# A change to a kernel

A Trainium2 kernel in raw Bass. Each change is traced through the code before it is run; then its result is given, and at the end why.

## The inputs

From the reference program:

~~~python
kernel_name = 'mk_xattn_ffn_d2_seqx_r4_8c0225'
~~~

The reference program's inputs, by name, type and shape:

~~~text
x: float32 [8, 256, 512]
ctx_512: float32 [8, 256, 128]
L0_xattn_Wq: float32 [512, 512]
L0_xattn_Wkv_expand: float32 [1024, 128]
L0_xattn_Wout: float32 [512, 512]
L0_ffn_W1: float32 [2048, 512]
L0_ffn_W2: float32 [512, 2048]
L1_xattn_Wq: float32 [2048, 512]
L1_xattn_w_kc_q: float32 [16, 128, 384]
L1_xattn_w_kc_kv: float32 [16, 128, 128]
L1_xattn_W_qr: float32 [16, 384, 64]
L1_xattn_W_kr: float32 [16, 128, 64]
L1_xattn_Wo: float32 [512, 2048]
L1_ffn_router_w: float32 [8, 512]
L1_ffn_down_w: float32 [8, 16, 512]
L1_ffn_up_w: float32 [8, 512, 16]
~~~

## The kernel

This version passes the check below. Parts that the changes do not touch are left out, as marked.

~~~python
from contextlib import ExitStack
import concourse.bass as bass
from concourse import mybir
F32 = mybir.dt.float32
F32R = mybir.dt.float32r
BF16 = mybir.dt.bfloat16
U32 = mybir.dt.uint32
U16 = mybir.dt.uint16
ALU = mybir.AluOpType
ACT = mybir.ActivationFunctionType
AX = mybir.AxisListType
P = 128
B, S, D = 8, 256, 512
TPB = S // P
TILES = B * TPB
DC = D // P
CTX = 128
DMA = 16
EPS = 1e-5
# ... lines 20 to 29 left out
    last = None
# ... lines 31 to 33 left out
        last = pe.matmul(out, lh, rh, start=False, stop=stop and n == len(pairs) - 1)
    return last
def f32(ap):
    return ap.bitcast(F32)
class Memory:
# ... lines 39 to 45 left out
    def sb(self, name, shape, dt=F32):
        return self.stack.enter_context(self.nc.sbuf_tensor(f"{self.phase}_{name}", shape, dt))
    def ps(self, name, shape, dt=F32):
        return self.stack.enter_context(self.nc.psum_tensor(f"{self.phase}_{name}", shape, dt))
    def sem(self, name):
        return self.stack.enter_context(self.nc.semaphore(f"{self.phase}_{name}"))
    def block(self):
        return self.nc.Block()
class Store:
    UNIT = 4 * 1024
    def __init__(self, nc, memory, units):
        self.nc, self.offset = nc, -(-nc.sbuf_base // 32) * 32
        memory.sb("store", [P, units * self.UNIT // 4])
    def place(self, name, start, shape, dt=F32):
        return self.nc.alloc_sbuf_tensor_at(name, shape, dt, offset=self.offset + start * self.UNIT)[:]
def tile_stats(dve, x_tile, stats, mean_var):
    dve.bn_stats(stats, x_tile)
    dve.drain()
    return dve.bn_aggr(mean_var, stats)
def inverse_deviations(nc, phase, mv, rstd, loads=(), scale=1.0):
    with Memory(nc, phase) as m:
# ... lines 67 to 70 left out
        with m.block() as block:
            @block.sync
            def _(sp):
                for dst, src, arrived in loads:
                    sp.dma_start(dst, src).then_inc(arrived, DMA)
            @block.vector
            def _(dve):
                dve.tensor_scalar(var[:, :], mv[:, :, 1], EPS, None, ALU.add).then_inc(var_ready, 1)
                dve.wait_ge(dev_ready, 1)
                dve.reciprocal(rstd[:, :], dev[:, :])
                dve.drain()
                dve.tensor_tensor(sq[:, :], rstd[:, :], rstd[:, :], ALU.mult)
                dve.drain()
                dve.tensor_tensor(sq[:, :], sq[:, :], var[:, :], ALU.mult)
                dve.drain()
                dve.tensor_scalar(sq[:, :], sq[:, :], -0.5 * scale, 1.5 * scale, ALU.mult, ALU.add)
                dve.drain()
                dve.tensor_tensor(rstd[:, :], rstd[:, :], sq[:, :], ALU.mult)
            @block.scalar
            def _(act):
# ... lines 91 to 97 left out
def pool_deviations(pool, mv, rstd, var, sq, power, tiles, scale=1.0):
    pool.tensor_scalar(var[:, :], mv[:, tiles, 1], EPS, None, ALU.add)
    pool.drain()
    pool.tensor_tensor(rstd[:, tiles], var[:, :], power[:, :], ALU.pow)
    pool.drain()
    pool.tensor_tensor(sq[:, :], rstd[:, tiles], rstd[:, tiles], ALU.mult)
    pool.drain()
    pool.tensor_tensor(sq[:, :], sq[:, :], var[:, :], ALU.mult)
    pool.drain()
    pool.tensor_scalar(sq[:, :], sq[:, :], -0.5 * scale, 1.5 * scale, ALU.mult, ALU.add)
    pool.drain()
    pool.tensor_tensor(rstd[:, tiles], rstd[:, tiles], sq[:, :], ALU.mult)
# ... lines 110 to 137 left out
                for part in (("TY", "TZ", "TX") if kind == "T" else (kind,)):
                    yield part, own, i
def layer0_attention(nc, io, X, mv, rstd, ident, identb, store, w1, w2, w_mean, early):
    SCALE = float(HD0) ** -0.5
    with Memory(nc, "a") as m:
        wq_h, wq_l, wo_h, wo_l = (store.place(name, at, [P, DC, D], F32R)
                                  for name, at in (("wq0_h", 8), ("wq0_l", 10), ("wo0_h", 14), ("wo0_l", 16)))
        wkv_h, wkv_l = store.place("wkv0_h", 12, [P, 2 * D], F32R), store.place("wkv0_l", 13, [P, 2 * D], F32R)
        mask = m.sb("mask", [P, 4, P], BF16)
        wq_raw, wo_raw = (store.place(name, at, [P, DC, D]) for name, at in (("wq0_raw", 0), ("wo0_raw", 3)))
        wkv_raw = store.place("wkv0_raw", 2, [P, 2 * D])
        var, sq, power = m.sb("var", [P, TPB]), m.sb("sq", [P, TPB]), m.sb("power", [P, TPB])
        first_stats = m.sb("first_stats", [P, TILES, 6])
        loads = [(0, 1), (1, 2)] + [(TPB * b, TPB * b + TPB) for b in range(1, B)]
        x_in, wq_in = [m.sem(f"x_in{i}") for i in range(len(loads))], [m.sem(f"wq_in{c}") for c in range(DC)]
        wkv_in, wo_in = [m.sem(f"wkv_in{i}") for i in range(2)], m.sem("wo_in")
# ... lines 154 to 160 stand in the diff
        ones, part, total, limit = (m.sb("ones", [P, P]), m.sb("part", [P, 2, 12]), m.sb("total", [P, 2]), m.sb("limit", [P, 2]))
        thrown = store.place("w_thrown", 25, [P, 2 * D], BF16)
        ones_ready, act_summed, w_summed, crossed, limit_ready, signed, quantised, restated = (
            m.sem(n) for n in ("ones_ready", "act_summed", "w_summed", "crossed", "limit_ready", "signed", "quantised", "restated"))
        def quantised_part(i, start, width):
            k, at = start // F, start % F
# ... lines 167 to 172 stand in the diff
        early_y_ready, early_quant, early_turned = m.sem("early_y_ready"), m.sem("early_quant"), m.sem("early_turned")
        yT_h = m.sb("yT_h0", [P, DC, S], F32R)[:], store.place("a_yT_h1", 19, [P, DC, S], F32R)
        yT_l = m.sb("yT_l0", [P, DC, S], F32R)[:], store.place("a_yT_l1", 20, [P, DC, S], F32R)
        ctx_raw = [m.sb(f"ctx_raw{i}", [P, S]) for i in range(2)]
        cT_h = [m.sb(f"cT_h{i}", [P, S], F32R) for i in range(2)]
        cT_l = [m.sb(f"cT_l{i}", [P, S], F32R) for i in range(2)]
        qk_h, qk_l = m.sb("qk_h", [P, 2, GROUPS, S], F32R), m.sb("qk_l", [P, 2, GROUPS, S], F32R)
        V = [store.place(f"V0_{i}", at, [P, TPB, D]) for i, at in enumerate((27, 18))]
        neg_max, sums, inv = (m.sb(n, [P, 2, 2, 2]) for n in ("neg_max", "sums", "inv"))
        probs = [m.sb(f"probs{i}", [P, 4, 3 * P]) for i in range(2)]
        pT = m.sb("pT", [P, 4, 3 * P])
        c_h, c_l = m.sb("c_h", [P, 4, S], F32R), m.sb("c_l", [P, 4, S], F32R)
        stats = m.sb("stats", [P, TPB, 6])
        s = m.ps("s", [P, 4, D])
        work = [m.ps(f"work{i}", [P, D]) for i in range(BANKS0)]
        ctx_in, ctx_hi, ctx_lo = m.sem("ctx_in"), m.sem("ctx_hi"), m.sem("ctx_lo")
        y_ready, y_turned, y_hi, y_lo = (m.sem(n) for n in ("y_ready", "y_turned", "y_hi", "y_lo"))
# ... lines 190 to 199 left out
        with m.block() as block:
            @block.sync
            def _(sp):
                x_tiles = io["x"].rearrange("(t p) d -> p t d", p=P)
                wq, wo = (io[name].rearrange("(c p) n -> p c n", p=P) for name in ("wq0", "wo0"))
                def load_x(i):
                    tiles = slice(*loads[i])
                    sp.dma_start(X[:, tiles, :], x_tiles[:, tiles, :]).then_inc(x_in[i], DMA)
                def load_context(b):
                    if b >= 2:
                        sp.wait_ge(ctx_lo, b - 1)
                    sp.dma_start(ctx_raw[b % 2][:, :], io["ctxT"][:, b * S:(b + 1) * S]).then_inc(ctx_in, DMA)
                def load_w2(k):
                    sp.wait_ge(quantised, 4 * (k + 1))
                    sp.dma_start(w_raw[1][:, k * F:(k + 1) * F].rearrange("p (c n) -> p c n", c=FC // CH), w_src[1][k]
                                 ).then_inc(w_in[1][k], DMA)
                load_x(0)
                load_x(1)
                sp.dma_start(ident[:, :], io["ident"]).then_inc(ident_in, DMA)
                for c in range(DC):
                    sp.dma_start(wq_raw[:, c, :], wq[:, c, :]).then_inc(wq_in[c], DMA)
                load_context(0)
                for i in range(2):
                    half = slice(i * D, (i + 1) * D)
                    sp.dma_start(wkv_raw[:, half], io["wkv0"][:, half]).then_inc(wkv_in[i], DMA)
                sp.dma_start(mask[:].bitcast(U16), io["mask"].rearrange("p (q k) -> p q k", q=4)).then_inc(mask_in, DMA)
                load_x(2)
                sp.wait_ge(ctx_in, DMA)
                load_context(1)
                for i in range(3, len(loads)):
                    load_x(i)
                sp.dma_start(wo_raw, wo).then_inc(wo_in, DMA)
                sp.wait_ge(ctx_in, 2 * DMA)
# ... lines 233 to 239 stand in the diff
                sp.wait_ge(wo_lo, DC)
                for k in range(CH):
                    sp.dma_start(w_raw[0][:, k * F:(k + 1) * F], w_src[0][:, k, :]).then_inc(w_in[0][k], DMA)
                for b in range(4, B):
                    sp.wait_ge(ctx_in, b * DMA)
                    load_context(b)
                    if b >= B - 2:
                        load_w2(b - (B - 2))
                load_w2(2)
                load_w2(3)
            @block.tensor
            def _(pe):
                def take_bank(piece):
                    if piece in held_by:
                        kind, b, i = held_by[piece]
                        slot = b * 4 + i
# ... lines 256 to 272 left out
                def scores(b, i):
# ... lines 274 to 277 left out
                        pe.wait_ge(mask_in, DMA)
                    if slot > 0:
                        pe.wait_ge(exped, 2 * slot)
                    for t, width in enumerate((P, S)):
                        out, tok, keys = slice(t * P, t * P + width), slice(t * P, (t + 1) * P), slice(0, width)
                        for n, (q, k) in enumerate(((qk_l, qk_h), (qk_h, qk_l), (qk_h, qk_h))):
                            for h in range(4):
                                rows = slice(32 * h, 32 * h + 32)
                                pe.matmul(s[:, h, out], q[rows, 0, i, tok], k[rows, 1, i, keys], start=t == 0 and n == 0,
                                          stop=False, tile_position=(32 * h, 0))
                    for q in range(4):
                        for h in range(4):
                            rows, tok = slice(32 * h, 32 * h + 32), slice(32 * q, 32 * q + 32)
                            last = pe.matmul(s[tok, h, 0:4 * P].rearrange("p (t k) -> p t k", t=2)[:, :, 0:P], identb[rows, rows],
                                             mask[rows, q, :].unsqueeze(1).broadcast_to([32, 2, P]), start=False, stop=True,
                                             tile_position=(32 * h, 32 * q))
                    last.then_inc(scored, 1)
# ... lines 295 to 301 stand in the diff
                        last = pe.transpose(out[:, c * P:(c + 1) * P], y[:, i, c * P:(c + 1) * P], ident[:, :])
                    last.then_inc(y_turned, 1)
                def project(b, i, out):
                    h, l, ch, cl = yT_h[b % 2], yT_l[b % 2], cT_h[b % 2], cT_l[b % 2]
# ... lines 306 to 312 stand in the diff
                    if i == 0:
                        pe.wait_ge(ctx_lo, b + 1)
                        if b == 0:
                            pe.wait_ge(k_lo, 1)
                    products(pe, out[:, S:2 * S], [(wkv_h[:, cols], wkv_l[:, cols], ch[:, :], cl[:, :])]).then_inc(projected, 1)
                def values(b, i, out):
                    pe.wait_ge(ctx_lo, b + 1)
                    if b == 0 and i == 0:
                        pe.wait_ge(v_lo, 1)
                    tok = slice(i * P, (i + 1) * P)
                    products(pe, out[:, :], [(cT_h[b % 2][:, tok], cT_l[b % 2][:, tok], wkv_h[:, D:2 * D], wkv_l[:, D:2 * D])]
                             ).then_inc(valued, 1)
                def turn_probs(kind, b, i, out):
                    slot = b * 4 + i
                    pe.wait_ge(normed, 2 * slot + (1 if kind == "TY" else 2))
                    if kind == "TX":
# ... lines 329 to 337 left out
                def weigh_values(b, i, out):
# ... lines 339 to 342 left out
                    for h in range(4):
                        head, rows = slice((4 * i + h) * HD0, (4 * i + h + 1) * HD0), slice(32 * h, 32 * h + 32)
# ... lines 345 to 347 left out
                    for h in range(4):
                        head, rows = slice((4 * i + h) * HD0, (4 * i + h + 1) * HD0), slice(32 * h, 32 * h + 32)
                        last = pe.matmul(out[rows, P:S], V[b % 2][:, 1, head], pT[:, h, S:S + P], start=False, stop=True,
                                         tile_position=(0, 32 * h))
                    last.then_inc(weighted, 1)
                def project_out(b, i, out):
                    if i == 0:
                        pe.wait_ge(c_lo, (b + 1) * 4)
                        if b == 0:
                            pe.wait_ge(wo_lo, DC)
                    tok = slice(i * P, (i + 1) * P)
                    products(pe, out[:, :], [(c_h[:, j, tok], c_l[:, j, tok], wo_h[:, j, :], wo_l[:, j, :])
                                             for j in range(4)]).then_inc(put_out, 1)
                def add_sums(i, out):
                    pe.wait_ge(ones_ready, 1)
                    pe.wait_ge(w_summed, i + 1)
                    pe.matmul(out[:, 0:1], ones[:, :], total[:, i:i + 1], start=True, stop=True).then_inc(crossed, 1)
                def turn_early_tokens(out):
                    pe.wait_ge(early_quant, 1)
                    for c in range(DC):
# ... lines 368 to 373 stand in the diff
                        continue
                    out = take_bank((kind, b, i))
                    if kind == "lnt":
                        turn_y(b, i, out)
                    elif kind == "proj":
                        project(b, i, out)
                    elif kind == "v":
                        values(b, i, out)
                    elif kind == "pv":
                        weigh_values(b, i, out)
                    elif kind == "out":
                        project_out(b, i, out)
                    elif kind == "mean":
                        add_sums(i, out)
                    elif kind == "xt":
                        turn_early_tokens(out)
# ... lines 390 to 392 left out
            def _(act):
# ... lines 394 to 404 left out
                def split_y(b, i):
                    if not b < B:
                        return
                    act.wait_ge(y_turned, b * TPB + i + 1)
# ... lines 409 to 417 left out
                def exponentials(b, i, pair, q):
# ... lines 419 to 423 left out
                    at = slice(q * P, (2 * q + 1) * P)
# ... lines 425 to 463 left out
                for c in range(DC):
                    act.wait_ge(wq_in[c], DMA)
                    act.activation(wq_h[:, c, :], wq_raw[:, c, :], ACT.Copy).then_inc(wq_hi, 1)
# ... lines 467 to 469 left out
                for i in range(2):
                    half = slice(i * D, (i + 1) * D)
# ... lines 472 to 538 left out
            def _(pool):
                def normalise_y(b, i):
                    if not b < B:
                        return
                    pool.wait_ge(y_turned, (b - 1) * TPB + i + 1)
                    tile = b * TPB + i
                    pool.tensor_scalar(y[:, i, :], X[:, tile, :], mv[:, tile, 0:1], rstd[:, tile:tile + 1],
                                       ALU.subtract, ALU.mult).then_inc(y_ready, 1)
                def normalise(b, i):
                    for pair in range(2):
                        pool.wait_ge(inverted, 2 * (b * 4 + i) + pair + 1)
                        for q in range(2):
                            p = probs[i % 2][:, 2 * pair:2 * pair + 2, q * P:(2 * q + 1) * P]
                            last = pool.tensor_tensor(p, p, inv[:, pair, q, :].unsqueeze(2).broadcast_to([P, 2, (q + 1) * P]),
                                                      ALU.mult)
                        last.then_inc(normed, 1)
                def split_wo(c):
# ... lines 556 to 562 stand in the diff
                    for i in range(TPB):
                        pool.tensor_scalar(y[:, i, :], X[:, i, :], mv[:, i, 0:1], rstd[:, i:i + 1], ALU.subtract, ALU.mult
                                           ).then_inc(early_y_ready, 1)
                def feed_forward_deviations(b):
                    pool.wait_ge(restated, b + 1)
# ... lines 568 to 577 stand in the diff
                normalise_y(1, 0)
                normalise_y(1, 1)
                for b in range(B):
                    normalise(b, 0)
                    if b == 0:
                        deviations(2)
                        normalise_y(2, 0)
                        normalise_y(2, 1)
                    normalise(b, 1)
                    if b == 0:
                        for c in range(DC):
                            split_wo(c)
                    if b + 3 < B:
                        deviations(b + 3)
                    if b > 0:
                        normalise_y(b + 3, 0)
# ... lines 594 to 605 left out
            def _(dve):
                def split_context(b):
# ... lines 608 to 610 left out
                    dve.tensor_tensor(cT_l[b % 2][:, :], ctx_raw[b % 2][:, :], f32(cT_h[b % 2][:, :]), ALU.subtract).then_inc(ctx_lo, 1)
                def split_y(b, i):
# ... lines 613 to 615 left out
                    tok, out = slice(i * P, (i + 1) * P), work[bank_of["lnt", b, i]]
                    dve.tensor_tensor(yT_l[b % 2][:, :, tok], out[:, :].rearrange("p (c t) -> p c t", c=DC),
                                      f32(yT_h[b % 2][:, :, tok]), ALU.subtract).then_inc(y_lo, 1)
                def split_proj(b, i):
# ... lines 620 to 623 left out
                    dve.tensor_tensor(qk_l[:, :, i, :], out[:, :].rearrange("p (a t) -> p a t", a=2), f32(qk_h[:, :, i, :]),
                                      ALU.subtract).then_inc(proj_lo, 1)
                def maxima(b, i, pair):
                    if pair == 0:
                        dve.wait_ge(scored, b * 4 + i + 1)
                    for q in range(2):
                        last = dve.tensor_reduce(neg_max[:, pair, q, :], s[:, 2 * pair:2 * pair + 2, q * P:(2 * q + 1) * P],
                                                 AX.X, ALU.max, negate=True)
# ... lines 632 to 647 left out
                def split_c(b, i):
# ... lines 649 to 651 left out
                    dve.tensor_tensor(c_l[:, i, :], work[bank_of["pv", b, i]][:, 0:S], f32(c_h[:, i, :]), ALU.subtract
# ... lines 653 to 658 left out
                def add_output(b, i):
# ... lines 660 to 662 left out
                    xt = X[:, b * TPB + i, :]
                    dve.tensor_tensor(xt, xt, work[bank_of["out", b, i]][:, :], ALU.add).then_inc(added, 1)
                def new_stats(b):
# ... lines 666 to 668 left out
                    for i in range(TPB):
                        dve.bn_stats(stats[:, i, :], X[:, b * TPB + i, :])
                    dve.drain()
                    for i in range(TPB):
                        last = dve.bn_aggr(mv[:, b * TPB + i, :], stats[:, i, :])
                    last.then_inc(restated, 1)
                def sum_weights(i, j):
                    if j % 4 == 0:
                        dve.wait_ge(w_in[i][2 + j // 4], DMA)
                    dve.tensor_reduce(part[:, i, 4 + j:5 + j], w_raw[i][:, (8 + j) * D:(9 + j) * D], AX.X, ALU.add,
                                      apply_absolute_value=True)
                    if j == 7:
                        dve.drain()
                        dve.wait_ge(act_summed, 4 * (i + 1))
                        dve.tensor_reduce(total[:, i:i + 1], part[:, i, :], AX.X, ALU.add).then_inc(w_summed, 1)
                def weight_limit(i):
                    dve.wait_ge(crossed, i + 1)
                    dve.tensor_scalar(w_mean[:, i:i + 1], work[bank_of["mean", 0, i]][:, 0:1], 1.0 / (F * D), 1e-5,
                                      ALU.mult, ALU.max)
                    dve.drain()
                    dve.tensor_scalar(limit[:, i:i + 1], w_mean[:, i:i + 1], 0.5, None, ALU.mult)
# ... lines 690 to 693 left out
                    dve.scalar_tensor_tensor(q, w_raw[i][:, j * D:(j + 1) * D], limit[:, i:i + 1], q, ALU.is_gt, ALU.min
                                             ).then_inc(quantised, 1)
                def weights_at(b, pos):
                    n = b * DVE_POS + pos
                    for i in range(2):
                        if 0 <= n - SUM_DVE[i] < 8:
                            sum_weights(i, n - SUM_DVE[i])
                        for j in range(16):
                            if n == quantise_at(i, j):
                                quantise(i, j)
                def first_statistics(i):
                    dve.wait_ge(x_in[i], DMA)
                    for tile in range(*loads[i]):
                        dve.bn_stats(first_stats[:, tile, :], X[:, tile, :])
                def measure(b):
                    dve.drain()
# ... lines 710 to 723 stand in the diff
                split_y(0, 1)
                split_context(0)
                dve.wait_ge(wkv_hi, 1)
                dve.tensor_tensor(wkv_l[:, 0:D], wkv_raw[:, 0:D], f32(wkv_h[:, 0:D]), ALU.subtract).then_inc(k_lo, 1)
                first_statistics(2)
                measure(1)
                split_proj(0, 0)
                first_statistics(3)
                measure(2)
                split_proj(0, 1)
                for b in range(B):
                    invert(b - 1, 3, 1)
                    copy_probs(b - 1, 2)
                    if b > 0:
                        split_proj(b, 3)
                    maxima(b, 0, 0)
# ... lines 740 to 750 left out
                    if b == 0:
# ... lines 752 to 758 left out
                        measure(3)
# ... lines 760 to 776 left out
                    if b == 0:
                        first_statistics(5)
                        measure(4)
# ... lines 780 to 791 left out
                    if b == 0:
                        first_statistics(6)
                        measure(5)
# ... lines 795 to 806 left out
                    if b == 0:
                        first_statistics(7)
                        measure(6)
                    if b == 1:
                        first_statistics(8)
                        measure(7)
                def quantise_early_tokens(i):
                    one = slice(i, i + 1)
                    dve.wait_ge(early_y_ready, i + 1)
                    dve.tensor_reduce(early_amax[:, one], y[:, i, :], AX.X, ALU.max, apply_absolute_value=True)
                    dve.drain()
                    dve.tensor_scalar(early_unit[:, one], early_amax[:, one], 1e-5, 1.0 / 127.0, ALU.max, ALU.mult)
                    dve.drain()
                    dve.reciprocal(early_scale[:, one], early_unit[:, one])
                    dve.tensor_scalar(early_s1[:, one], early_unit[:, one], w_mean[:, 0:1], None, ALU.mult)
                    dve.drain()
                    dve.tensor_scalar(early_yr, y[:, i, :], early_scale[:, one], MAGIC, ALU.mult, ALU.add)
                    dve.drain()
                    dve.tensor_scalar(early_xq[i], early_yr, -MAGIC, 127.0, ALU.add, ALU.min).then_inc(early_quant, 1)
# ... lines 826 to 834 left out
def layer0_feed_forward(nc, io, X, mv, rstd, identb, w1, w2, mean, early, ahead, ahead_in):
    with Memory(nc, "b") as m:
# ... lines 837 to 841 left out
        s2, var, sq, power = m.sb("s2", [P, 2]), m.sb("var", [P, TPB]), m.sb("sq", [P, TPB]), m.sb("power", [P, TPB])
# ... lines 843 to 865 left out
        with m.block() as block:
            @block.sync
            def _(sp):
                wq, kcq, wqr, kckv = ahead
                sp.dma_start(kcq, io["kcq"].rearrange("h (c p) k -> p h c k", p=P)).then_inc(ahead_in, DMA)
                sp.dma_start(wqr, io["wqr"].rearrange("h (c p) r -> p h c r", p=P)).then_inc(ahead_in, DMA)
                sp.dma_start(wq, io["wq1"].rearrange("(h k) d -> k h d", k=P)).then_inc(ahead_in, DMA)
                sp.dma_start(kckv, io["kckv"].rearrange("h k d -> k h d")).then_inc(ahead_in, DMA)
            @block.tensor
            def _(pe):
# ... lines 876 to 912 left out
            def _(act):
                def step(t, par):
# ... lines 915 to 924 left out
                    if has(t, 2):
                        for n in range(2):
                            act.wait_ge(upped, 2 * t + n + 5)
                            cols = slice(n * F // 2, (n + 1) * F // 2)
# ... lines 929 to 935 left out
            def _(pool):
                pool.memset(power[:, :], -0.5)
                for t in range(EARLY, TILES):
                    if t == TILES // 2:
                        pool.wait_ge(remeasured, 1)
                        pool_deviations(pool, mv, rstd, var, sq, power, slice(TILES - TPB, TILES))
                    after(pool, x_quant, t - 1 - EARLY)
                    pool.tensor_scalar(y[t % 2][:, :], X[:, t, :], mv[:, t, 0:1], rstd[:, t:t + 1], ALU.subtract, ALU.mult
                                       ).then_inc(y_ready, 1)
            @block.vector
            def _(dve):
                def scales(i):
                    dve.drain()
                    dve.tensor_scalar(unit[:, i:i + 1], amax[:, i:i + 1], 1e-5, 1.0 / 127.0, ALU.max, ALU.mult)
                    dve.drain()
                    return dve.reciprocal(q_scale[:, i:i + 1], unit[:, i:i + 1])
                def add_output(t, par):
                    dve.wait_ge(downed, t + 1)
                    xt = X[:, t, :]
                    dve.scalar_tensor_tensor(xt, down[:, :], s2[:, par:par + 1], xt, ALU.mult, ALU.add
                                             ).then_inc(added, 1)
                def scale_hidden(t, par):
                    dve.wait_ge(silued, 2 * t + 2)
                    dve.tensor_reduce(amax[:, 1:2], h[par][:, :], AX.X, ALU.max, apply_absolute_value=True)
                    scales(1).then_inc(h_scaled, 1)
                    dve.tensor_scalar(s2[:, par:par + 1], unit[:, 1:2], mean[:, 1:2], None, ALU.mult)
                def quantise_tokens(t, par):
# ... lines 963 to 965 left out
                    dve.tensor_reduce(amax[:, 0:1], y[par][:, :], AX.X, ALU.max, apply_absolute_value=True)
                    scales(0)
                    dve.tensor_scalar(s1[:, par:par + 1], unit[:, 0:1], mean[:, 0:1], None, ALU.mult)
                    dve.drain()
                    dve.tensor_scalar(yr[:, :], y[par][:, :], q_scale[:, 0:1], MAGIC, ALU.mult, ALU.add)
                    dve.drain()
                    dve.tensor_scalar(xq[par][:, :], yr[:, :], -MAGIC, 127.0, ALU.add, ALU.min).then_inc(x_quant, 1)
                def quantise_hidden(t):
                    dve.wait_ge(h_rounded, t + 1)
                    after(dve, h_turned, 2 * t)
                    dve.tensor_scalar(hq[:, :], hr[:, :], -MAGIC, 127.0, ALU.add, ALU.min).then_inc(h_quant, 1)
                def new_stats(t):
                    tile_stats(dve, X[:, t, :], stats[:, :], mv[:, t, :])
# ... lines 979 to 991 left out
                def measure_last_tiles():
                    for i in range(TPB):
                        dve.bn_stats(last_stats[:, i, :], X[:, TILES - TPB + i, :])
                    dve.drain()
                    for i in range(TPB):
                        last = dve.bn_aggr(mv[:, TILES - TPB + i, :], last_stats[:, i, :])
# ... lines 998 to 1003 left out
def score_weights(nc, A_h, A_l, ahead, ahead_in, ident, loads, kr, kr_h, kr_l, kr_in, tokens_and_context):
    with Memory(nc, "cw") as w:
        wq, kcq, wqr, _ = ahead
# ... lines 1007 to 1015 left out
        with w.block() as block:
            @block.sync
            def _(sp):
                for dst, src, arrived in loads[0]:
                    sp.dma_start(dst, src).then_inc(arrived, DMA)
                sp.wait_ge(midT_made, 2)
                for dst, src, arrived in loads[1]:
                    sp.dma_start(dst, src).then_inc(arrived, DMA)
            @block.gpsimd
            def _(pool):
                tokens_and_context(pool)
            @block.tensor
            def _(pe):
# ... lines 1029 to 1064 left out
            def _(act):
# ... lines 1066 to 1087 left out
            def _(dve):
                for n in range(2 * DC):
                    cols = slice(n // DC * D, (n // DC + 1) * D)
                    dve.wait_ge(A_hi, n + 1)
                    dve.tensor_tensor(A_l[:, n % DC, cols], turned[n % 4][:, :], f32(A_h[:, n % DC, cols]),
                                      ALU.subtract).then_inc(A_lo, 1)
                dve.wait_ge(kr_hi, 1)
                dve.tensor_tensor(kr_l[:, :], kr[:, :], f32(kr_h[:, :]), ALU.subtract)
def layer1_attention(nc, io, X, mv, rstd, ident, store, ahead, ahead_in, expert_raw, expert_in, first):
    with Memory(nc, "c") as m:
        A_h, A_l = (store.place(name, at, [P, DC, H1 * R1], F32R) for name, at in (("A_h", 21), ("A_l", 0)))
        VO_h, VO_l = (store.place(name, at, [P, H1, D], F32R) for name, at in (("VO_h", 4), ("VO_l", 12)))
        wo, wo_in = store.place("wo1", 12, [P, H1, D]), m.sem("wo_in")
# ... lines 1101 to 1107 left out
        def make_rope(pool, b, par):
            pool.wait_ge(ctx_in, (b + 1) * DMA)
            pool.tensor_tensor(ctx_raw[:], ctx_raw[:], table[:], ALU.mult)
            pool.drain()
            pool.tensor_tensor(ctx_sum[:], ctx_raw[:, 0:2, :], ctx_raw[:, 2:4, :], ALU.add)
# ... lines 1113 to 1115 left out
            pool.tensor_tensor(kv_l[par][:], ctx_sum[:], f32(kv_h[par][:]), ALU.subtract).then_inc(kv_ready, 1)
# ... lines 1117 to 1120 left out
        def tokens_and_context(pool):
            pool.memset(all_power[:, :], -0.5)
            pool.drain()
            pool_deviations(pool, mv, rstd, all_var, all_sq, all_power, slice(0, TILES))
            for t in range(TPB):
                pool.tensor_scalar(y[:, t, :], X[:, t, :], mv[:, t, 0:1], rstd[:, t:t + 1], ALU.subtract, ALU.mult
# ... lines 1127 to 1136 left out
        own = (slice(0, R1), slice(R1, P))
        neg_max, sums, inv = m.sb("neg_max", [P, 4]), m.sb("sums", [P, 4]), m.sb("inv", [P, 4])
        probs = [store.place(f"probs1_{i}", at, [P, 4, S]) for i, at in enumerate((20, 25))]
        pT_h, pT_l = m.sb("pT_h", [P, 2, 2 * S], F32R), m.sb("pT_l", [P, 2, 2 * S], F32R)
        c_h, c_l = (store.place(name, at, [P, 2 * S], F32R) for name, at in (("c1_h", 26), ("c1_l", 27)))
# ... lines 1142 to 1150 left out
        outed, added, measured = m.sem("outed"), m.sem("added"), m.sem("measured")
        first_y, first_yT_h, first_yT_l, wd_h, wd_l, wu_h, wu_l = first
# ... lines 1153 to 1164 left out
        def b_no(b, slot, what, last=False):
# ... lines 1166 to 1173 left out
        with m.block() as block:
            @block.sync
            def _(sp):
                for dst, name in zip(expert_raw, ("wd", "wu", "iota")):
                    src = io[name].rearrange("(c p) n -> p c n", p=P) if name == "wd" else io[name]
                    sp.dma_start(dst[:], src).then_inc(expert_in, DMA)
                for b in range(1, B):
                    sp.wait_ge(kv_ready, b)
                    sp.dma_start(ctx_raw[:], io["ctx1"][b:b + 1, :, :, :].rearrange("b p a s -> p (b a) s")
                                 ).then_inc(ctx_in, DMA)
            @block.gpsimd
            def _(pool):
# ... lines 1186 to 1189 left out
                def deviations(b):
                    pool.wait_ge(measured, b + 1)
                    pool_deviations(pool, mv, rstd, var, sq, all_power[:, 0:TPB], slice(b * TPB, b * TPB + TPB))
                for b in range(1, B):
                    rope(b)
                    if b >= 2:
                        deviations(b - 2)
                deviations(B - 2)
                def normalise_first(b):
                    for t in range(TPB):
                        tile = b * TPB + t
                        last = pool.tensor_scalar(first_y[b][:, t, :], X[:, tile, :], mv[:, tile, 0:1], rstd[:, tile:tile + 1],
                                                  ALU.subtract, ALU.mult)
                    last.then_inc(first_y_ready, 1)
                wd, wu, _ = expert_raw
                pool.wait_ge(a_made, a_no(B - 1, LASTP - 1, "proj") + 1)
                normalise_first(0)
                for i, cols in enumerate((slice(0, G + E), slice(G + E, S))):
                    pool.wait_ge(wd_hi, i + 1)
                    pool.tensor_tensor(wd_l[:, :, cols], wd[:, :, 0:cols.stop - cols.start], f32(wd_h[:, :, cols]), ALU.subtract)
                normalise_first(1)
                pool.wait_ge(wu_hi, 1)
                pool.tensor_tensor(wu_l, wu[:], f32(wu_h), ALU.subtract)
            @block.tensor
            def _(pe):
# ... lines 1215 to 1220 left out
                def project(par, p, n):
                    pe.wait_ge(a_free, n)
                    cols = slice(p * P, (p + 1) * P)
# ... lines 1224 to 1227 left out
                def scores(b, p, n_proj):
# ... lines 1229 to 1231 left out
                    k = slice(S, 2 * S)
                    for t in range(TPB):
                        q = slice(t * P, (t + 1) * P)
# ... lines 1235 to 1249 left out
                def attend(s, par, n):
                    pe.wait_ge(b_free, n)
                    for k in range(2):
                        pe.wait_ge(turn_lo, 2 * s + k + 1)
                        kv = slice(k * P, (k + 1) * P)
# ... lines 1255 to 1325 left out
            def _(act):
# ... lines 1327 to 1381 left out
                wd, wu, _ = expert_raw
# ... lines 1383 to 1393 left out
            def _(dve):
                def normalise_y(b):
                    for t in range(TPB):
                        tile = b * TPB + t
                        dve.tensor_scalar(y[:, t, :], X[:, tile, :], mv[:, tile, 0:1], rstd[:, tile:tile + 1],
                                          ALU.subtract, ALU.mult).then_inc(y_ready, 1)
                def split_y(t, n):
                    bank, hi, free = ((bank_a, a_hi, a_free), (bank_b, b_hi, b_free))[t]
                    dve.wait_ge(hi, n + 1)
                    cols = slice(t * P, (t + 1) * P)
                    dve.tensor_tensor(yT_l[:, :, cols], bank[:, :].rearrange("p (c t) -> p c t", c=DC), f32(yT_h[:, :, cols]),
                                      ALU.subtract).then_inc(free, 1)
                def split_proj(n):
                    dve.wait_ge(a_hi, n + 1)
                    dve.tensor_tensor(qk_l[:, :], bank_a[:, :], f32(qk_h[:, :]), ALU.subtract).then_inc(a_free, 1)
                def split_context(n):
                    dve.wait_ge(b_hi, n + 1)
                    dve.tensor_tensor(c_l[:, :], bank_b[:, :], f32(c_h[:, :]), ALU.subtract).then_inc(b_free, 1)
                def split_probs(s):
                    for k in range(2):
                        dve.wait_ge(turn_hi, 2 * s + k + 1)
                        dve.tensor_tensor(pT_l[:, k, :], turn[k][:, :], f32(pT_h[:, k, :]), ALU.subtract).then_inc(turn_lo, 1)
                def maxima(s):
                    for h in range(2):
                        dve.wait_ge(scored, 2 * s + h + 1)
                        dve.tensor_reduce(neg_max[:, 2 * h:2 * h + 2], score[h][:, :, :], AX.X, ALU.max, negate=True
                                          ).then_inc(maxed, 1)
                def normalise(s, p):
# ... lines 1422 to 1424 left out
                    for i in range(4):
                        last = dve.tensor_scalar(probs[p % 2][:, i, :], probs[p % 2][:, i, :], inv[:, i:i + 1], None, ALU.mult)
                    last.then_inc(normed, 1)
                def add_output(b):
                    for t in range(TPB):
                        xt = X[:, b * TPB + t, :]
                        dve.wait_ge(outed, b * TPB + t + 1)
                        dve.tensor_tensor(xt, xt, acc[t][:, :], ALU.add).then_inc(added, 1)
                def new_stats(b, t):
                    tile = b * TPB + t
                    tile_stats(dve, X[:, tile, :], stats[:, t, :], mv[:, tile, :])
                    if t == TPB - 1:
                        dve.drain().then_inc(measured, 1)
                def split_values(heads):
                    for h in heads:
                        dve.wait_ge(vo_hi, h + 1)
                        dve.tensor_tensor(VO_l[:, h, :], VO_BANKS[h][:, :], f32(VO_h[:, h, :]), ALU.subtract
# ... lines 1442 to 1475 left out
                for t in range(TPB):
                    dve.wait_ge(first_hi, t + 1)
                    dve.tensor_tensor(first_yT_l[:, t, :, :].rearrange("p c t -> p (c t)"),
                                      score[t][:].rearrange("p a s -> p (a s)"),
                                      f32(first_yT_h[:, t, :, :]).rearrange("p c t -> p (c t)"), ALU.subtract)
                split_context(b_no(B - 1, LASTP, "pv", True) + 1)
                add_output(B - 1)
def layer1_experts(nc, out_dram, X, mv, rstd, ident, iota, first):
    GE, WIDTH = G + E, 256
    UP = 3
    with Memory(nc, "d") as m:
        y, first_yT_h, first_yT_l, wd_h, wd_l, wu_h, wu_l = first
        two = lambda name, shape, dt=F32: [m.sb(f"{name}{i}", shape, dt) for i in range(2)]
        yT_h, yT_l = (first_yT_h, m.sb("yT_h1", [P, TPB, DC, P], F32R)), (first_yT_l, m.sb("yT_l1", [P, TPB, DC, P], F32R))
        last_stats, var, sq, power = (m.sb("last_stats", [P, TPB, 6]), m.sb("var", [P, TPB]), m.sb("sq", [P, TPB]),
                                      m.sb("power", [P, TPB]))
# ... lines 1492 to 1501 left out
        y_ready, turned, y_hi, y_lo, measured = (m.sem(n) for n in ("y_ready", "turned", "y_hi", "y_lo", "measured"))
# ... lines 1503 to 1506 left out
        def normalise_y(eng, b):
            for t in range(TPB):
                tile = b * TPB + t
                last = eng.tensor_scalar(y[b % 2][:, t, :], X[:, tile, :], mv[:, tile, 0:1], rstd[:, tile:tile + 1],
                                         ALU.subtract, ALU.mult)
            return last
        with m.block() as block:
            @block.sync
            def _(sp):
                dst = out_dram.rearrange("(t p) d -> p t d", p=P)
                for tile in range(TILES):
                    sp.wait_ge(added, tile + 1)
                    sp.dma_start(dst[:, tile, :], X[:, tile, :]).then_inc(stored, DMA)
                sp.wait_ge(stored, TILES * DMA)
            @block.tensor
            def _(pe):
# ... lines 1523 to 1530 left out
                def expert_out(b):
                    pe.wait_ge(g_lo, b + 1)
                    for t in range(TPB):
                        tile, tok = b * TPB + t, slice(t * P, (t + 1) * P)
# ... lines 1535 to 1563 left out
            def _(act):
# ... lines 1565 to 1595 left out
            def _(pool):
# ... lines 1597 to 1600 left out
                def apply_gates(b):
# ... lines 1602 to 1605 left out
                    pool.tensor_tensor(units, units, gates, ALU.mult).then_inc(g_ready, 1)
                pool.memset(power[:, :], -0.5)
                for s in steps:
# ... lines 1609 to 1612 left out
                    if s == 0:
                        pool.wait_ge(measured, 1)
                        pool_deviations(pool, mv, rstd, var, sq, power, slice(TILES - TPB, TILES))
            @block.vector
            def _(dve):
                def choose(b):
# ... lines 1619 to 1626 left out
                    dve.tensor_scalar(neg_max[b % 2][:, :], top[:, :, 0], -1.0, None, ALU.mult).then_inc(maxed, 1)
# ... lines 1628 to 1635 left out
                    dve.tensor_tensor(mask[b % 2][:], chosen[:, :, 0, :], chosen[:, :, 1, :], ALU.add)
                def gates(b):
# ... lines 1638 to 1641 left out
                    dve.tensor_tensor(gate[b % 2][:], mask[b % 2][:], w[:], ALU.mult)
                    dve.drain()
                    dve.tensor_tensor(gate[b % 2][:], gate[b % 2][:], total[:, :].unsqueeze(2).broadcast_to([P, TPB, E]),
                                      ALU.mult).then_inc(gated, 1)
                for t in range(TPB):
                    dve.bn_stats(last_stats[:, t, :], X[:, TILES - TPB + t, :])
                dve.drain()
                for t in range(TPB):
                    last = dve.bn_aggr(mv[:, TILES - TPB + t, :], last_stats[:, t, :])
                last.then_inc(measured, 1)
                for s in steps:
                    if 1 <= s + 2 < B:
                        b = s + 2
                        dve.wait_ge(y_hi, b)
                        dve.tensor_tensor(yT_l[b % 2][:], turn[:], f32(yT_h[b % 2][:]), ALU.subtract).then_inc(y_lo, 1)
# ... lines 1657 to 1660 left out
                    if 0 <= s - 1 < B:
                        for tile in range((s - 1) * TPB, s * TPB):
                            dve.wait_ge(upped, tile + 1)
                            dve.tensor_tensor(X[:, tile, :], X[:, tile, :], up[tile % UP][:, :], ALU.add).then_inc(added, 1)
                    if 0 <= s < B:
                        dve.wait_ge(g_hi, s + 1)
                        dve.tensor_tensor(g_l[s % 2][:, :], turn_g[:, 0:TPB * P], f32(g_h[s % 2][:, :]), ALU.subtract
                                          ).then_inc(g_lo, 1)
def program(nc, io, out):
    with Memory(nc, "g") as g:
        X = g.sb("x", [P, TILES, D])
        mv = g.sb("mean_var", [P, TILES, 2])
        rstd = g.sb("rstd", [P, TILES])
        ident = g.sb("ident", [P, P])
        identb = g.sb("identb", [P, P], BF16)
        store = Store(nc, g, 28)
        w1 = store.place("w1", 21, [P, DC, F], BF16)
        w2 = [store.place(f"w2_{k}", at, [P, FC // CH, D], BF16) for k, at in enumerate((25, 0, 1, 2))]
        w_mean = g.sb("w_mean", [P, 2])
        ahead = (store.place("wq1", 4, [P, H1, D]), store.place("kcq", 12, [P, H1, 3, P]),
                 store.place("wqr", 18, [P, H1, 3, R1]), store.place("kckv", 26, [P, H1, CTX]))
        ahead_in = g.sem("ahead_in")
        early = ([store.place(f"early_xq{i}", 3, [P, 3, D], BF16)[:, i, :] for i in range(TPB)],
                 store.place("early_xqT", 3, [P, 3, DC, P], BF16)[:, 2, :, :], g.sb("early_s1", [P, TPB]))
        expert_raw = (g.sb("wd", [P, DC, G + E]), g.sb("wu", [P, D]), g.sb("iota", [P, E]))
        expert_in = g.sem("expert_in")
        layer0_attention(nc, io, X, mv, rstd, ident, identb, store, w1, w2, w_mean, early)
        layer0_feed_forward(nc, io, X, mv, rstd, identb, w1, w2, w_mean, early, ahead, ahead_in)
        first = ([store.place(f"d_y{i}", 21 + i, [P, TPB, D]) for i in range(2)],
                 store.place("d_yT_h0", 1, [P, TPB, DC, P], F32R), store.place("d_yT_l0", 2, [P, TPB, DC, P], F32R),
                 store.place("d_wd_h", 23, [P, DC, S], F32R), store.place("d_wd_l", 24, [P, DC, S], F32R),
                 store.place("d_wu_h", 0, [P, D], F32R), store.place("d_wu_l", 3, [P, D], F32R))
        layer1_attention(nc, io, X, mv, rstd, ident, store, ahead, ahead_in, expert_raw, expert_in, first)
        layer1_experts(nc, out, X, mv, rstd, ident, expert_raw[2], first)
# ... lines 1695 to 1743 left out
~~~

## The check

Each version is built for the chip and then run in the instruction-level simulator with its race detector on. The run must end, and the outputs must be finite and agree with the reference within bounds. A version can fail by a data race, a semaphore race, a deadlock, NaN or inf, wrong values, a read of memory that it has not written, or a refusal by the build. The simulator fills memory that was never written with NaN and refuses most reads of bytes that still belong to an earlier tile. The race detector takes semaphore waits and drains, with what follows from them, as order. Queue order serves between TensorE's matmuls and transposes, except in the row-tile case below; on another engine it does not order a compute instruction's write after an earlier compute instruction's read, whatever the distance. It also counts as data races, when nothing orders them, two engines on one PSUM bank and 32-partition quadrant, reads included; two matmuls from different row tiles of one tiling mode into one bank and quadrant; and two Pool instructions in which different Q7 cores both read or both write the same 16 partitions, the cores being counted from each operand's start partition. A wait on an engine's compute instruction covers its earlier compute instructions. Most reads of SBUF or PSUM bytes last written under another tensor's name are refused, padding included.

## Change 1, to the kernel above

~~~diff
--- before.py
+++ after.py
@@ -154,7 +154,9 @@
         ident_in, mask_in, identb_made = m.sem("ident_in"), m.sem("mask_in"), m.sem("identb_made")
         wq_hi, wq_lo, wkv_hi, k_lo, v_lo, wo_hi, wo_lo = (
             m.sem(n) for n in ("wq_hi", "wq_lo", "wkv_hi", "k_lo", "v_lo", "wo_hi", "wo_lo"))
-        measured, rstd0_ready, y0_ready = m.sem("measured"), m.sem("rstd0_ready"), m.sem("y0_ready")
+        measured, wq_lo_pool, y0_ready = m.sem("measured"), m.sem("wq_lo_pool"), m.sem("y0_ready")
+        first_var, first_sq = m.sb("first_var", [P, TPB]), m.sb("first_sq", [P, TPB])
+        first_var_ready, first_root_ready = m.sem("first_var_ready"), m.sem("first_root_ready")
         w_raw = [store.place(f"w{i + 1}_raw", 0, [P, CH * F]) for i in range(2)]
         w_src = (io["w1"].rearrange("(c p) n -> p c n", p=P), io["w2"].rearrange("(k c p) n -> k p c n", p=P, k=CH))
         w_in = [[m.sem(f"w{i + 1}_in{k}") for k in range(CH)] for i in range(2)]
@@ -167,6 +169,7 @@
             flat = w1[:, k, :] if i == 0 else w2[k].rearrange("p c n -> p (c n)")
             return flat[:, at:at + width]
         y = store.place("y0", 26, [P, TPB, D])
+        blank, blanked = store.place("blank", 5, [P, S], BF16), m.sem("blanked")
         early_xq, early_xqT, early_s1 = early
         early_yr = store.place("early_yr", 27, [P, D])
         early_amax, early_unit, early_scale = (m.sb(n, [P, TPB]) for n in ("early_amax", "early_unit", "early_scale"))
@@ -233,7 +236,9 @@
                 load_context(2)
                 sp.wait_ge(ctx_in, 3 * DMA)
                 load_context(3)
-                sp.wait_ge(wq_lo, DC)
+                sp.wait_ge(wq_lo, DC // 2)
+                sp.wait_ge(wq_lo_pool, DC // 2)
+                sp.wait_ge(y_turned, 1)
                 sp.wait_ge(k_lo, 1)
                 sp.wait_ge(v_lo, 1)
                 sp.wait_ge(mask_in, DMA)
@@ -295,7 +300,7 @@
                 def turn_y(b, i, out):
                     if b == 0:
                         pe.wait_ge(ident_in, DMA)
-                        pe.wait_ge(y0_ready, 1)
+                        pe.wait_ge(y0_ready, i + 1)
                     else:
                         pe.wait_ge(y_ready, (b - 1) * TPB + i + 1)
                     for c in range(DC):
@@ -306,7 +311,8 @@
                     if i == 0:
                         pe.wait_ge(y_lo, (b + 1) * TPB)
                         if b == 0:
-                            pe.wait_ge(wq_lo, DC)
+                            pe.wait_ge(wq_lo, DC // 2)
+                            pe.wait_ge(wq_lo_pool, DC // 2)
                     cols = slice(i * P, (i + 1) * P)
                     products(pe, out[:, 0:S], [(wq_h[:, c, cols], wq_l[:, c, cols], h[:, c, :], l[:, c, :])
                                                for c in range(DC)])
@@ -368,6 +374,11 @@
                         last = pe.transpose(out[:, 0:D // 2].bitcast(BF16)[:, c * P:(c + 1) * P], early_xq[0][:, c * P:(c + 1) * P],
                                             identb[:, :])
                     last.then_inc(early_turned, 1)
+                def keep_busy(n):
+                    for _ in range(n):
+                        pe.matmul(s[:, 0, 0:S], blank[:, 0:P], blank[:, :], start=True, stop=True)
+                pe.wait_ge(blanked, 1)
+                keep_busy(36)
                 for kind, b, i in steps:
                     if kind == "S":
                         scores(b, i)
@@ -556,7 +567,7 @@
                     pool.wait_ge(wo_hi, c + 1)
                     pool.tensor_tensor(wo_l[:, c, :], wo_raw[:, c, :], f32(wo_h[:, c, :]), ALU.subtract).then_inc(wo_lo, 1)
                 def deviations(b):
-                    pool.wait_ge(measured, b + 1)
+                    pool.wait_ge(measured, b)
                     return pool_deviations(pool, mv, rstd, var, sq, power, slice(b * TPB, b * TPB + TPB), SCALE)
                 def early_tokens():
                     pool.wait_ge(y_turned, TILES)
@@ -568,10 +579,14 @@
                     pool_deviations(pool, mv, rstd, var, sq, power, slice(b * TPB, b * TPB + TPB))
                 pool.memset(power[:, :], -0.5)
                 pool.memset(ones[:, :], 1.0).then_inc(ones_ready, 1)
-                deviations(0).then_inc(rstd0_ready, 1)
-                pool.wait_ge(y0_ready, 1)
+                pool.drain()
+                pool.wait_ge(first_var_ready, 1)
+                pool.tensor_tensor(rstd[:, 0:TPB], first_var[:, :], power[:, :], ALU.pow).then_inc(first_root_ready, 1)
                 pool.wait_ge(ident_in, DMA)
                 pool.tensor_copy(identb[:, :], ident[:, :]).then_inc(identb_made, 1)
+                for c in range(DC // 2, DC):
+                    pool.wait_ge(wq_hi, c + 1)
+                    pool.tensor_tensor(wq_l[:, c, :], wq_raw[:, c, :], f32(wq_h[:, c, :]), ALU.subtract).then_inc(wq_lo_pool, 1)
                 pool.wait_ge(wkv_hi, 2)
                 pool.tensor_tensor(wkv_l[:, D:2 * D], wkv_raw[:, D:2 * D], f32(wkv_h[:, D:2 * D]), ALU.subtract).then_inc(v_lo, 1)
                 deviations(1)
@@ -710,14 +725,28 @@
                     for tile in range(b * TPB, b * TPB + TPB):
                         dve.bn_aggr(mv[:, tile, :], first_stats[:, tile, :])
                     dve.drain().then_inc(measured, 1)
+                dve.memset(blank[:, :], 0.0).then_inc(blanked, 1)
                 first_statistics(0)
                 first_statistics(1)
-                measure(0)
-                dve.wait_ge(rstd0_ready, 1)
+                dve.drain()
+                for tile in range(TPB):
+                    dve.bn_aggr(mv[:, tile, :], first_stats[:, tile, :])
+                dve.drain()
+                first = slice(0, TPB)
+                dve.tensor_scalar(first_var[:, :], mv[:, first, 1], EPS, None, ALU.add).then_inc(first_var_ready, 1)
+                dve.wait_ge(first_root_ready, 1)
+                dve.tensor_tensor(first_sq[:, :], rstd[:, first], rstd[:, first], ALU.mult)
+                dve.drain()
+                dve.tensor_tensor(first_sq[:, :], first_sq[:, :], first_var[:, :], ALU.mult)
+                dve.drain()
+                dve.tensor_scalar(first_sq[:, :], first_sq[:, :], -0.5 * SCALE, 1.5 * SCALE, ALU.mult, ALU.add)
+                dve.drain()
+                dve.tensor_tensor(rstd[:, first], rstd[:, first], first_sq[:, :], ALU.mult)
+                dve.drain()
                 for i in range(TPB):
-                    last = dve.tensor_scalar(y[:, i, :], X[:, i, :], mv[:, i, 0:1], rstd[:, i:i + 1], ALU.subtract, ALU.mult)
-                last.then_inc(y0_ready, 1)
-                for c in range(DC):
+                    dve.tensor_scalar(y[:, i, :], X[:, i, :], mv[:, i, 0:1], rstd[:, i:i + 1], ALU.subtract, ALU.mult
+                                      ).then_inc(y0_ready, 1)
+                for c in range(DC // 2):
                     dve.wait_ge(wq_hi, c + 1)
                     dve.tensor_tensor(wq_l[:, c, :], wq_raw[:, c, :], f32(wq_h[:, c, :]), ALU.subtract).then_inc(wq_lo, 1)
                 split_y(0, 0)
~~~

### Trace

1. The hunks, in order.
- Semaphores: `rstd0_ready` goes; `wq_lo_pool`, `first_var_ready`, `first_root_ready` come, with SBUF `first_var` and `first_sq`, [128, 2] fp32.
- `blank` is placed at store unit 5, [128, 256] BF16, with semaphore `blanked`.
- SP: `wq_lo` 4 becomes `wq_lo` 2 plus `wq_lo_pool` 2, plus `y_turned` 1.
- PE `turn_y`: `y0_ready` 1 becomes `i + 1`. `project`: the same split of `wq_lo`.
- PE: 36 matmuls on `blank` into `s[:, 0, 0:S]` before `steps`.
- Pool: `deviations` waits `measured >= b`; the first root is one `pow`; chunks 2 and 3 of `wq_l` move here.
- DVE: memset of `blank`; statistics, Newton step and `y` for batch 0; `wq_l` chunks 0 and 1.

2. Space. The growth is two 8-byte tensors, 64 bytes if padded to 32. The printed tensors add up as follows, taking GROUPS as 4 and G+E as about 136, whose definitions are not printed. Global: X 32768, mv 128, rstd 64, ident 512, identb 256, store 114688, `w_mean` and `early_s1` 64, wd 2176, wu 2048, iota 32, giving 152736. Phase a: mask 1024, small ones about 1248, yT 8192, contexts 6144, qk 16384, the three maxima/sum arrays 96, probs 12288, pT 6144, c 8192, stats 64, giving 59776. The total is about 212512, and 212576 with the growth, against about 208 KiB. It is close, and left-out lines may hold further tensors, so the sum cannot be completed. The printed lines show no overflow. `blank` takes no new space, as it lies inside the store.

3. Who else owns unit 5? `w1` is [P, 4, F] BF16 at 21 and `w2_0` sits at 25, which fits F = 2048. Phase a holds `wq_raw` in units 0-1, `wkv_raw` in 2, `wo_raw` in 3-4 and `wq_h` in 8-9. The only printed overlap is `w_raw`, 32 KiB in units 0-7, whose chunk k=2 covers units 4-5. The bytes read by PE were last written under the name `blank` by `dve.memset(blank[:, :], 0.0)`, all 256 columns, before `pe.wait_ge(blanked, 1)`. The name check is satisfied.

4. Can the DMA into `w_raw[0]` chunk 2 overtake PE's reads of `blank`? SP now has `sp.wait_ge(y_turned, 1)` ahead of the `w_raw[0]` loop. `y_turned` is raised by the last transpose of `turn_y`, which PE issues after the 36 matmuls. The check states that a wait on an engine's compute instruction covers its earlier compute instructions. The DVE memset is covered too, because PE waited for `blanked`. Reads and write are both ordered before the DMA.

5. Are the 36 matmuls legal? The stationary operand is 128x128 BF16, the moving one 128x256, and the output 256 fp32 columns, 1 KiB of the 2 KiB bank `s[:, 0]`. The Trainium skill's PSUM page allows up to 512 columns in one bank. Each has `start=True`, so no old value enters, and zeros give zeros. The writes repeat on one bank from one array position, so queue order serves.

6. Does `s` bank 0 clash with `scores(0, 0)`, which uses row tiles at `(32 * h, 0)`? Head 0 writes bank 0 from a 32-row tile, while `keep_busy` uses the whole array, which is another tiling mode. The wait before the first scores is in left-out lines 274-277. The q and k operands that scores reads come from `qk_h`/`qk_l`, and `qk_l` comes from DVE reading PE's `project` output, issued after `keep_busy`. DVE and ACT read `s` only after `scored`. For has_written bits, scores opens each head's bank with `start=t == 0 and n == 0` on a 128-partition output, and on the skill's PSUM page this clears all four quadrants of the bank. The old bits do not survive.

7. Batch 0 statistics. DVE runs `first_statistics(0)` and `(1)` (tiles 0 and 1), then drain, two `bn_aggr`, drain, then `first_var` with inc. Pool has memset `power`, memset `ones`, `pool.drain()`, wait `first_var_ready` 1, `pow` into `rstd[:, 0:2]`, inc. DVE waits `first_root_ready` 1. Its own write of `first_var` is visible by then, since Pool waited on it. The next three operations each have a drain between, and so does the in-place `rstd` product before the `y` writes. The formula is r*(1.5 - 0.5*r*r*var)*SCALE, as in `pool_deviations(..., SCALE)`. Pool's write to `rstd` precedes all DVE accesses. No race and no change of value.

8. Is `pow` with `power` legal on Pool? The same operation with the same [128, 2] shapes stands in `pool_deviations`. All operands are SBUF and start at partition 0, so each Q7 core works on its own 16 partitions.

9. Count of `measured`. `measure(0)` is gone. `measure(1)` brings it to 1, and `deviations(1)` waits 1. `measure(2)` brings 2 for `deviations(2)`, and `measure(7)` brings 7 for `deviations(7)`. Each wait still needs exactly its own batch. `mv[:, 0:2]` is next rewritten by `new_stats(0)`, behind many waits and drains on DVE, and Pool no longer reads its first value.

10. `y`. DVE increments `y0_ready` for i = 0 and i = 1. `turn_y(0, 0)` waits 1 and `turn_y(0, 1)` waits 2, each the instruction that wrote `y[:, i, :]`. Does removing `pool.wait_ge(y0_ready, 1)` expose `normalise_y(1, i)` writing `y`? It waits `y_turned >= i + 1`, which PE raises after reading and after its `y0_ready` wait, so both the DVE write and the PE read come first. `deviations(1)` writes `rstd[:, 2:4]`, other bytes. `feed_forward_deviations(0)` rewrites columns 0-1 only after `restated` 1, long after DVE's use of them.

11. `wq_l`. DVE handles c = 0, 1 after `wq_hi` 1, 2; Pool handles c = 2, 3 after `wq_hi` 3, 4. ACT raised `wq_hi` after `wq_in[c]`, so `wq_raw` has landed. The two engines write different chunks. The counts end at 2 and 2, and each semaphore has one printed producer. `project(0, 0)` waits for both before reading all four. SP waits for both before overwriting `wq_raw`; ACT's reads are covered through `wq_hi` 4. The F32R output on Pool has the form of the existing `wkv_l` line.

12. Deadlock. SP issues x, ident and wq without a wait. DVE needs x, then Pool's root. Pool needs `first_var_ready`, ident, and `wq_hi` 4. ACT's wq loop waits only for `wq_in`. PE needs `blanked`, which DVE gives first, then ident and `y0_ready`. SP's `y_turned` 1 depends on x, ident and these engines, all fed earlier by SP. Pool reaches `v_lo` and `deviations(1)` without needing PE's project, and DVE reaches `measure(1)` after `split_y(0, 1)`, which needs only transposes and ACT. No cycle shows. Semaphores grow by a net three.

13. Weighing. No fault follows from the printed lines. The riskiest new access is `blank` inside the region of `w_raw`, closed by `sp.wait_ge(y_turned, 1)`. The residual risk is the unseen lines and the thin space sum of step 2. The forecast is a pass.

Verdict before the run: it passes the check (chance of passing: 90 in 100).

### Result

The version passed the check.

## Why change 1 passed

A near version failed with a data race:

~~~text
RaceCondition: Single-core race (core 0)
READ(a_power) without proper synchronization with prior op WRITE(a_power) which is Pool instruction #5, but this READ is only synchronized with Pool instructions through #4.
Prior Instruction I-4129 :  PL Memset out=[dt.float32@a_power_set:[[2, 128], [1, 2]]] mode=Const constant=3204448256 
Current Instruction I-4132 :  PL TensorTensor wait:S[a_first_var_ready]>=1 out=[dt.float32@g_rstd_set:[[16, 128], [1, 2]]] in=[dt.float32@a_first_var_set:[[2, 128], [1, 2]], dt.float32@a_power_set:[[2, 128], [1, 2]]] op=AluOpType.pow  update:S[a_first_root_ready]++1
~~~

From that version to this one:

~~~diff
--- before.py
+++ after.py
@@ -580,4 +580,5 @@
                 pool.memset(power[:, :], -0.5)
                 pool.memset(ones[:, :], 1.0).then_inc(ones_ready, 1)
+                pool.drain()
                 pool.wait_ge(first_var_ready, 1)
                 pool.tensor_tensor(rstd[:, 0:TPB], first_var[:, :], power[:, :], ALU.pow).then_inc(first_root_ready, 1)
~~~

The change could most easily have broken at `power`. In the old code `deviations(0)` went through `pool_deviations`, whose first `pool.drain()` stands between `pool.memset(power[:, :], -0.5)` and the `ALU.pow` that reads `power`. The change drops that call and issues the `pow` directly, so the inherited drain goes with it. The new `pool.drain()` after the memset of `ones` replaces it.

The near version lacks only that line. Its message names the pair: the Pool Memset of `a_power` (I-4129) and the Pool TensorTensor `pow` reading `a_power` (I-4132), "only synchronized with Pool instructions through #4", while the memset is #5. The wait `S[a_first_var_ready]>=1` cannot help, because DVE raises that semaphore without having waited on Pool's memset.

The deciding rule comes from the check and the message: semaphore waits and drains order accesses, while Pool's queue order does not make an earlier write safe to read.

The other new risk, `blank` inside the `w_raw` region, is held by `sp.wait_ge(y_turned, 1)`, since the transposes follow PE's reads of `blank`. What the near version would do on a chip is not run.

The trace in hindsight. Step 7 decided it for `power`: it lists `pool.drain()` between the memsets and the `pow`, but never says that this drain replaces the one inside `pool_deviations`. Step 13 ranked `blank` as riskiest, and the near version broke at `power` instead. One sentence of step 3 is false: `w_raw` is not the only printed overlap with unit 5. `wq1` and `VO_h` are both placed at unit 4 with shape `[P, H1, D]`. The `A_l` loop in `score_weights` spans 2 * D = 1024 columns, which is H1 * R1 with R1 below 128, so H1 is above 8 and both tensors cover unit 5. They are written in later phases, so the verdict does not turn on them. Recounted: 152736 + 59776 = 212512 bytes, 212576 with the growth, under about 208 KiB; net three semaphores; `wq_lo` and `wq_lo_pool` reach 2 each.

Step 2 rested on assumed GROUPS and G+E and on unseen tensors, and step 6 left the wait before the first scores to left-out lines. The pass settles both doubts for the build and the checker, not for the chip.

To carry over. When a change replaces a helper call on Pool by a direct instruction, list the drains inside the helper and check each operand written earlier on the same engine, such as a memset constant, for a drain or a covering wait before its read.
